# A change to a kernel

A Trainium2 kernel in raw Bass. Each change is traced through the code before it is run; then its result is given, and at the end why.

## The inputs

From the reference program:

~~~python
kernel_name = 'mk_seq_preln_d1_jaxref_r4_b1bb38'
~~~

The reference program's inputs, by name, type and shape:

~~~text
L0_attn_q_x: float32 [4, 2048, 256]
L0_attn_ln1_w: float32 [256]
L0_attn_ln1_b: float32 [256]
L0_attn_wq: float32 [256, 256]
L0_attn_bq: float32 [256]
L0_attn_wk: float32 [256, 256]
L0_attn_bk: float32 [256]
L0_attn_wv: float32 [256, 256]
L0_attn_bv: float32 [256]
L0_attn_wo: float32 [256, 256]
L0_attn_bo: float32 [256]
L0_attn_ln2_w: float32 [256]
L0_attn_ln2_b: float32 [256]
L0_attn_fc_w: float32 [256, 1024]
L0_attn_fc_b: float32 [1024]
L0_attn_proj_w: float32 [1024, 256]
L0_attn_proj_b: float32 [256]
L0_ffn_gate_w: float32 [8, 256]
L0_ffn_gate_b: float32 [8]
L0_ffn_expert_w: float32 [8, 256, 256]
L0_ffn_expert_b: float32 [8, 256]
~~~

## The kernel

This version passes the check below. Parts that the changes do not touch are left out, as marked.

~~~python
import numpy as np
from contextlib import ExitStack
import concourse.bass as bass
from concourse import mybir
BATCH, SEQ, D = 4, 2048, 256
H, HD = 16, 16
MLP = 4 * D
E = 8
TOP = 2
P = 128
NC = D // P
NM = MLP // P
T = 512
SUB = T // P
TILES = BATCH * SEQ // T
PER_BATCH = SEQ // T
RING = 4
XRING = 5
QKRING = 3
X2RING = 1
VRING = 3
SLOTS = 4
NQ = 4
QT = T // NQ
HALF = QT // 2
TB = 2
TA = 2 * TB
BLOCK = TA * H
KG = HALF // (2 * TA)
ROUNDS = 4
TERMS = ((0, 0), (1, 0), (0, 1))
EPS = 1e-5
DEN_EPS = 1e-6
LAG = {"L": -1, "DS": -1, "D1": -1, "X": -1, "DV": -1, "DQ": -1, "DK": -1, "K0": 1, "K1": 1, "VL": 1, "B0": 1, "B8": 1,
       "Y": 2, "YB": 2, "NS0": 2, "NL0": 2, "NS1": 2, "NL1": 2, "N0": 2, "N": 2, "A2": 2, "R": 2, "SA": 2, "H": 2, "J7": 3, "JA": 3, "XS": 4, "J2": 4, "Z": 4, "E": 4,
       "XL": 7, "F1": 7, "F3": 7, "F4": 7, "FX": 7, "F2": 7}
TAIL = ["DV", "DQ", "DK", "A2", "F1", "R", "B0", "F3", "F4", "SA", "H", "B8", "FX", "F2"]
HEAD_TAIL = ["XL", "E", "X", "J7", "JA", "YB", "G", "N", *TAIL]
FULL_TAIL = ["XL", "X", "J7", "JA", "YB", "E", "N", *TAIL]
MERGED = ["L", "XS", "M1", "J2", "Y", "NS0", "M2", "NL0", "K0", "DS", "Z", "M3", "NS1", "D1", "M4", "NL1", "VL", "N0", "K1"]
EARLY = ["L", "M1", "Y", "NS0", "M2", "NL0", "K0", "DS", "M3", "NS1", "D1", "M4", "NL1", "VL", "N0", "K1", "X", "J7", "JA", "YB",
         "N", "DV", "DQ", "A2", "R", "DK", "SA", "B0", "B8", "H"]
def experts(t):
    return [f"F1:{t}", f"F3:{t}", f"F4:{t}", f"FX:{t}"]
def iterations():
    yield 0, ["WV", "DS:0", "L:1", "D1:0", "X:0", "DV:0", "DS:1", "DQ:0", "L:2", "D1:1", "DK:0"]
    yield 1, ["X:1", "K0", "WS", "VL", "DV:1", "DQ:1", "DS:2", "L:3", "DK:1", "D1:2", "B0", "B8", "K1"]
    yield 2, ["K0", "Y", "B1", "NS0", "X:2", "DV:2", "B2", "NL0", "DQ:2", "B3", "NS1", "NL1", "VL", "N0", "K1",
              "DS:3", "D1:3", "DK:2", "YB", "X:3", "DV:3", "N", "DQ:3", "A2", "R", "DK:3", "SA", "B0", "B8", "H"]
    yield 3, EARLY
    for i in range(4, 7):
        yield i, [
            s for t in EARLY for s in {"L": ["L", "XS"], "Y": ["J2", "Y"], "M3": ["Z", "M3"], "YB": ["YB", "E"]}.get(t, [t])]
    for i in range(7, TILES):
        names = MERGED + (HEAD_TAIL if i % PER_BATCH == PER_BATCH - 1 else FULL_TAIL)
        yield i, [s for s in names if i < TILES - 1 or s not in ("L", "DS", "D1", "X", "DV", "DQ", "DK")]
    yield 16, ["XS", "M1", "J2", "Y", "NS0", "M2", "NL0", "K0", "Z", "M3", "NS1", "M4", "NL1", "VL", "N0", "K1", "XL",
               "J7", "JA", "YB", "E", "N", "F1", "F3", "F4", "A2", "R", "SA", "B0", "B8", "H", "FX", "F2"]
    yield 17, ["XS", "M1", "J2", "Y", "NS0", "M2", "NL0", "Z", "M3", "NS1", "M4", "NL1", "N0", "XL",
               "J7", "JA", "YB", "E", "N", "F1", "F3", "F4", "A2", "R", "SA", "H", "FX", "F2"]
    yield 18, ["XS", "C1", "J2", "C2", "Z", "C3", "C4", "XL:11", "J7", "JA", "E", "XS:15", "J2:15", "F1:11", "Z:15", "F3:11",
               "F4:11", "FX:11", "E:15", "F2:11", "G:15", "XL:12"]
    yield 19, experts(12)
    for t in range(13, TILES):
        yield t + 7, [f"F1:{t}", f"F2:{t - 1}", f"XL:{t}", *experts(t)[1:]]
    yield 23, ["F2:15"]
def of_round(r):
    return "BC" if r[0] == "M" else r[0], int(r[1]) - 1
def rounds(name):
    out = {}
    for r in range(ROUNDS):
        c, b = {
            "pw_full0": (1, 0), "pw_free0": (1, 0), "pw_full1": (1, 0), "pw_free1": (1, 0), "rest_ready": (2, 0),
            "sa_full0": (0, r % 2 == 0), "sa_free0": (0, r % 2 == 0), "sa_full1": (0, r % 2 == 0), "sa_free1": (0, r % 2 == 0),
            "sc_full": (0, r == 1), "sc_free": (0, r == 1),
        }[name]
        out.update({f"B{r + 1}": int(b), f"C{r + 1}": int(c), f"M{r + 1}": int(b) + int(c)})
    return out
INC = {
    "sa_full0": {"X": 1, "DV": 1, "DK": 1, **rounds("sa_full0")}, "sa_free0": {"X": 1, "DV": 1, "DK": 1, **rounds("sa_free0")},
    "sa_full1": {"X": 1, "DV": 1, "DK": 1, **rounds("sa_full1")}, "sa_free1": {"X": 1, "DV": 1, "DK": 1, **rounds("sa_free1")},
    "sb_full0": {"E": 1, "A2": 1}, "sb_free0": {"E": 1, "A2": 1}, "sb_full1": {"E": 1, "A2": 1}, "sb_free1": {"E": 1, "A2": 1},
    "pw_full0": {"WV": 1, "WS": 1, "DQ": 1, "F1": 1, "H": 1, "G": 1, **rounds("pw_full0")},
    "pw_free0": {"WV": 1, "WS": 1, "DQ": 1, "F1": 1, "H": 1, "G": 1, **rounds("pw_free0")},
    "pw_full1": {"DQ": 1, "F1": 1, "H": 1, **rounds("pw_full1")},
    "pw_free1": {"DQ": 1, "F1": 1, "H": 1, **rounds("pw_free1")},
    "sc_full": {"B8": 1, **rounds("sc_full")}, "sc_free": {"B8": 1, **rounds("sc_free")},
    "pj_full0": {"J7": 1, "F3": 1, "F2": 1}, "pj_free0": {"JA": 1, "F3": 1, "F2": 1},
    "pj_full1": {"J7": 1, "F3": 1, "F2": 1}, "pj_free1": {"JA": 1, "F3": 1, "F2": 1},
    "x_in": {"L": 16},
    "x2_out": {"XS": 16}, "x2_in": {"XL": 16},
    "var_ready": {"DS": 1, "A2": 1}, "rstd_ready": {"DS": 1, "A2": 1},
    "varz_ready": {"J2": 1}, "rstdz_ready": {"J2": 1},
    "xhat_ready": {"D1": 1},
    "f_ready": {"DQ": NC, "DK": NC},
    "q_out": {"DQ": 32}, "k_out": {"DK": 32}, "v_out": {"DV": 16 * 2 * SUB},
    "kq_in0": {"K0": 32 * NQ}, "kq_in1": {"K1": 32 * NQ}, "v_in": {"VL": 32 * TA},
    "nd_out": {"NS0": 16, "NS1": 16}, "num_in0": {"NL0": 48}, "num_in1": {"NL1": 48},
    "attnT_ready": {"N": 1},
    "y_ready": {"Y": 1}, "yb_ready": {"YB": 1}, "s_ready": {"P": 1, "SA": 1},
    "h_ready": {"R": 1}, "rest_ready": rounds("rest_ready"), "h_round": {"H": NC},
    "z_ready": {"Z": 1},
    "bv_ready": {"WV": 1}, "v_ready": {"DV": 2}, "pool_ready": {"G": 1}, "logit_ready": {"G": 1}, "gexp_ready": {"G": 1}, "gate_ready": {"G": 1},
    "acc_ready": {"P": 1, "F1": 2, "F4": 2},
    "out_stored": {"P": 16, "F2": 16},
    "dve_chain": {"N0": 2, "N": 3, "DS": 2, "A2": 2, "J2": 2, "G": 13},
    "xw_in": {"P": 16, "FX": 32 * E}, "x_mm": {"P": 1, "FX": 2 * E}, "x_ge": {"P": 1, "FX": 2 * E},
    "x_sum": {"P": 1, "FX": 2 * E},
    "choice_ready": {"G": 1}, "chosen_in": {"P": 16, "G": 64},
    "pool_chain": {"YB": 1},
}
PARTS = {"DQ": (0, NC), "DK": (NC, 2 * NC)}
class Place:
    def __init__(self, name, i, base, names):
        self.stage, _, t = name.partition(":")
        self.i, self.base = i, base
        self.t = int(t) if t else i - LAG[self.stage] if self.stage in LAG else None
        self.sum_pending = self.stage in ("F1", "F2") and names[0].startswith("F1") and names[1].startswith("F2")
    def at(self, name, more=0):
        return self.base[name] + more
def walk(run):
    base = {name: by.get("P", 0) for name, by in INC.items()}
    for i, names in iterations():
        for name in names:
            place = Place(name, i, base, names)
            run(place)
            base = {sem: value + INC[sem].get(place.stage, 0) for sem, value in base.items()}
def build(nc, x, wqkv, wo, fcw, pjw, gw, ew, eb, cols, rows, ident_d, mask_d, out):
    f32 = mybir.dt.float32
    f32r = mybir.dt.float32r
    ALU = mybir.AluOpType
    ACT = mybir.ActivationFunctionType
    AX = mybir.AxisListType.X
    ctx = ExitStack()
    with ctx:
        def sb(name, shape, dt=f32):
            return ctx.enter_context(nc.sbuf_tensor(name, shape, dt))
        def sem(name):
            return ctx.enter_context(nc.semaphore(name))
        w_qkv = sb("w_qkv", [P, 3, NC, D])
# ... lines 141 to 146 left out
        NCOL = 4 * NC + 3 * NC + NM
# ... lines 148 to 174 left out
        xhT = sb("xhT", [P, NC, T])
# ... lines 176 to 178 left out
        feat_v = sb("feat_v", [P, SUB, D])
# ... lines 180 to 187 left out
        bv = sb("bv", [P, D])
# ... lines 189 to 206 left out
        choice_i = ctx.enter_context(nc.sbuf_tensor("choice_i", [P, 4], mybir.dt.int32))
        ps = ctx.enter_context(nc.psum_tensor("ps", [P, NQ, 512], f32))
        sa, sb2 = [ps[:, n] for n in range(2)], [ps[:, 2 + n] for n in range(2)]
        pw = [ctx.enter_context(nc.psum_tensor(f"pw{n}", [P, 512], f32))[:, :] for n in range(2)]
        pj = [ctx.enter_context(nc.psum_tensor(f"pj{n}", [P, 512], f32)) for n in range(2)]
        qk_dram = [nc.dram_tensor(f"scratch_{n}", (QKRING, 4 * NQ, D, HALF // 2), f32, kind="Internal").ap() for n in "qk"]
        x2_dram = nc.dram_tensor("scratch_x2", (TILES, P, SUB, D), f32, kind="Internal").ap()
        v_dram = nc.dram_tensor("scratch_v", (VRING, T, D), f32, kind="Internal").ap()
        nd_dram = nc.dram_tensor("scratch_nd", (NQ, 2 * HD, H, QT), f32, kind="Internal").ap()
        S = {name: sem(name) for name in INC}
# ... lines 217 to 225 left out
        def waiter(eng):
            def wait(name, value):
                if value > 0:
                    eng.wait_ge(S[name], value)
            return wait
        def qk_bank(j):
            return (pw[j], f"pw_full{j}") if j < NC else (sa[j % NC], f"sa_full{j % NC}")
        def more_chosen(eng):
            return eng.value_load(choice_i[0:1, TOP:TOP + 1], min_val=0, max_val=1)
        @block.sync
        def _(sp):
# ... lines 237 to 244 left out
            def run(p):
# ... lines 246 to 249 left out
                    sp.dma_start(x_sb[:, p.t % XRING], x_t[p.t]).then_inc(S["x_in"], 16)
                if p.stage == "XS":
                    for u in range(2):
                        wait(f"pj_free{u}", at(f"pj_free{u}"))
                    sp.dma_start(x2_dram[p.t], x2_sb[:, p.t % X2RING]).then_inc(S["x2_out"], 16)
                if p.stage == "XL":
                    wait("x2_out", at("x2_out"))
                    wait("out_stored", at("out_stored"))
                    sp.dma_start(out_sb[:, :, :], x2_dram[p.t]).then_inc(S["x2_in"], 16)
                if p.stage == "DV":
                    wait("v_in", at("v_in", -INC["v_in"]["VL"]))
                    dst = v_dram[p.t % VRING].rearrange("(s b k g) d -> s b g k d", s=SUB, b=2, k=KG)
                    for s in range(SUB):
                        wait("v_ready", at("v_ready", s // 2 + 1))
                        for b in range(2):
                            sp.dma_start(dst[s, b], feat_v[P // 2 * b:P // 2 * (b + 1), s]).then_inc(S["v_out"], 16)
                if p.stage in ("DQ", "DK"):
                    for n, c in ((0, "q"),) if p.stage == "DQ" else ((1, "k"),):
                        for m in range(NC):
                            wait("f_ready", at("f_ready", m + 1))
                            sp.dma_start(qk_dram[n][p.t % QKRING].rearrange("u (c p) t -> c p u t", p=P)[m],
                                         fqk[:, NC * n + m].rearrange("p (u t) -> p u t", t=HALF // 2)
                                         ).then_inc(S[f"{c}_out"], 16)
                if p.stage == "VL":
                    wait("v_out", at("v_out"))
                    for v in range(2):
                        wait(f"sa_full{v}", at(f"sa_full{v}"))
                    if p.t == 0:
                        sp.wait_ge(const_done, 2)
# ... lines 279 to 282 left out
                if p.stage in ("K0", "K1"):
# ... lines 284 to 287 left out
                    for n, dst in ((0, qd), (1, kd)):
                        src = qk_dram[n][p.t % QKRING].rearrange("(j b v) (d h) t -> j b d v (h t)", b=2, v=2, h=H)
                        for j in range(NQ):
                            sp.dma_start(dst[32 * j:32 * j + HD, half].rearrange("p (v x) -> p v x", v=2), src[j, half]).then_inc(S[f"kq_in{half}"], 16)
                if p.stage in ("NS0", "NS1", "NL0", "NL1"):
                    half = int(p.stage[2])
                    part = slice(HALF * half, HALF * (half + 1))
                if p.stage in ("NS0", "NS1"):
                    for u in range(2):
                        wait(f"sa_free{u}", at(f"sa_free{u}"))
                    sp.dma_start(nd_dram.rearrange("j e h t -> (j e) h t")[:, :, part], ot[:, :, part]).then_inc(S["nd_out"], 16)
                if p.stage in ("NL0", "NL1"):
                    wait("attnT_ready", at("attnT_ready"))
                    wait("nd_out", at("nd_out"))
                    for c, dst in ((0, num[:, 0]), (1, num[:, 1]), (2, den)):
                        src = nd_dram[:, P // H * c:P // H * (c + 1)].rearrange("j e h t -> (e h) j t")
                        sp.dma_start(dst.rearrange("p (j t) -> p j t", j=NQ)[:, :, part], src[:, :, part]).then_inc(S[f"num_in{half}"], 16)
                if p.stage == "FX":
                    wait("choice_ready", at("choice_ready"))
# ... lines 307 to 319 left out
            walk(run)
            sp.wait_ge(S["out_stored"], 16 * (TILES + 1))
        @block.gpsimd
        def _(pool):
            wait = waiter(pool)
            nc.gpsimd.memset(mhalf[:, :], -0.5).then_inc(const_done, 1)
            nc.gpsimd.memset(vb[:, :, :], 1.0).then_inc(const_done, 1)
            nc.gpsimd.memset(held_act[:, :], 0.0).then_inc(const_done, 1)
            nc.gpsimd.memset(zero[:, :], 0.0).then_inc(const_done, 1)
            for j in range(NQ):
                nc.gpsimd.memset(den_eps[32 * j:32 * (j + 1)], DEN_EPS).then_inc(const_done, 1)
                pool.wait_ge(const_done, 5 + 2 * j)
                nc.gpsimd.memset(den_eps[32 * j:32 * j + HD], 0.0).then_inc(const_done, 1)
            pool.wait_ge(const_done, 4 + 2 * NQ)
            pool.wait_ge(w_in[3], 16)
            pool.sem_inc(S["s_ready"], 1)
            pool.sem_inc(S["acc_ready"], 1)
# ... lines 337 to 340 left out
            pool.sem_inc(S["chosen_in"], 16)
            def rows_of(lo):
                return row[:, lo:lo + D].unsqueeze(1).broadcast_to([P, SUB, D])
            def run(p):
                at = p.at
                if p.stage == "DS":
                    wait("var_ready", at("var_ready", 1))
                    nc.gpsimd.tensor_tensor(rs1[:, p.t % RING], var2[:, :, :],
                                            mhalf[:, :].rearrange("p (a s) -> p a s", a=2), ALU.pow).then_inc(S["rstd_ready"], 1)
                if p.stage == "DV":
                    wait("pw_free0", INC["pw_free0"]["WV"])
                    for u in range(2):
                        wait(f"sa_free{u}", at(f"sa_free{u}", 1))
                        half = feat_v[:, 2 * u:2 * u + 2]
                        nc.gpsimd.tensor_tensor(half, half, bv[:, :].unsqueeze(1).broadcast_to([P, 2, D]),
                                                ALU.add).then_inc(S["v_ready"], 1)
                if p.stage == "YB":
                    wait("y_ready", at("y_ready"))
                    for u in range(2):
                        wait(f"pj_free{u}", at(f"pj_free{u}"))
                    nc.gpsimd.tensor_tensor(x1[:, :, :], x1[:, :, :], rows_of(0), ALU.add).then_inc(S["yb_ready"], 1)
                    slot = x_sb[:, p.t % XRING]
                    nc.gpsimd.tensor_tensor(slot, slot, rows_of(D), ALU.add).then_inc(S["pool_chain"], 1)
                if p.stage == "A2":
                    wait("var_ready", at("var_ready", 1))
                    nc.gpsimd.tensor_tensor(rs[:, :], var2[:, 0], mhalf[:, 0:SUB], ALU.pow).then_inc(S["rstd_ready"], 1)
                if p.stage == "SA":
                    slot = x_sb[:, p.t % XRING]
                    wait("h_ready", at("h_ready"))
                    wait("acc_ready", at("acc_ready"))
                    wait("pool_chain", at("pool_chain"))
                    pool.sem_inc(held, 1)
                    nc.gpsimd.tensor_tensor(slot, slot, x1[:, :, :], ALU.add).then_inc(S["s_ready"], 1)
                if p.stage == "J2":
                    wait("varz_ready", at("varz_ready", 1))
                    nc.gpsimd.tensor_tensor(rsz[:, :], varz[:, :], mhalf[:, 0:SUB], ALU.pow).then_inc(S["rstdz_ready"], 1)
            walk(run)
        @block.scalar
        def _(act):
# ... lines 380 to 382 left out
            def run(p):
                at = p.at
                if p.stage == "X":
                    wait("rest_ready", at("rest_ready"))
                    wait("acc_ready", at("acc_ready"))
                    for c in range(NC):
                        wait(f"sa_full{c}", at(f"sa_full{c}", 1))
                        nc.scalar.activation(xhT[:, c], sa[c], ACT.Identity, scale=ln1w[:, c:c + 1],
                                             bias=ln1b[:, c:c + 1]).then_inc(S[f"sa_free{c}"], 1)
                if p.stage == "DV":
                    nc.scalar.activation(held_act[:, 1:2], held_act[:, 0:1], ACT.Exp)
                    wait("acc_ready", at("acc_ready"))
                    wait("v_out", at("v_out"))
                    for u in range(2):
                        wait(f"sa_full{u}", at(f"sa_full{u}", 1))
                        nc.scalar.activation(feat_v[:, 2 * u:2 * u + 2].rearrange("p s d -> p (s d)"), sa[u],
                                             ACT.Identity).then_inc(S[f"sa_free{u}"], 1)
                if p.stage in ("DQ", "DK"):
                    for j in range(*PARTS[p.stage]):
                        bank, full = qk_bank(j)
                        wait(full, at(full, 1))
                        wait("f_ready", at("f_ready", j % NC - 1))
                        nc.scalar.activation(expb[:, j % 2], bank[:, :], ACT.Exp, bias=b_qkv[:, j:j + 1])
                        nc.scalar.activation(relub[:, j % 2], bank[:, :], ACT.Relu,
                                             bias=b_qkv[:, j:j + 1]).then_inc(S[full.replace("full", "free")], 1)
                if p.stage == "H":
                    for c in range(NC):
                        wait(f"pw_full{c}", at(f"pw_full{c}", 1))
                        nc.scalar.activation(hT[:, 0, c], pw[c][:, :], ACT.Identity).then_inc(S["h_round"], 1)
                if p.stage[0] in "BCM" and p.stage not in ("B0", "B8"):
                    parts, r = of_round(p.stage)
                    for u in range(2):
                        if "C" in parts:
                            m = 2 * r + u
                            wait(f"pw_full{u}", at(f"pw_full{u}", 1))
                            if m == 0:
                                wait("acc_ready", at("acc_ready"))
                            wait("rest_ready", at("rest_ready", u - 1 if r else 0))
                            nc.scalar.activation(gelub[:, u], pw[u], ACT.Gelu, bias=b_fc[:, m:m + 1])
                            nc.scalar.activation(hidden[:, m % SLOTS, 0], pw[u], ACT.Gelu,
                                                 bias=b_fc[:, m:m + 1]).then_inc(S[f"pw_free{u}"], 1)
                        if "B" in parts and r % 2 == 0 and u == int(r == 0):
                            dst = ot[:, :, :].rearrange("p h (b v a k) -> p b v k h a", b=2, v=2, k=KG)
                            for v in range(2):
                                wait(f"sa_full{v}", at(f"sa_full{v}", 1))
                                src = sa[v].rearrange("p (k h a) -> p k h a", k=KG, h=H)
                                nc.scalar.activation(dst[:, r // 2, v], src, ACT.Identity,
                                                     bias=den_eps[:, :]).then_inc(S[f"sa_free{v}"], 1)
                if p.stage == "E":
                    for c in range(NC):
                        wait(f"sb_full{c}", at(f"sb_full{c}", 1))
                        nc.scalar.activation(zT[:, p.t % RING, c], sb2[c], ACT.Identity,
                                             accum_out=pooled[:, c, bass.ds(p.t % RING, 1)]).then_inc(S[f"sb_free{c}"], 1)
                if p.stage == "G":
                    wait("logit_ready", at("logit_ready", 1))
                    nc.scalar.activation(g8[:, EXP], g8[:, SHIFTED], ACT.Exp).then_inc(S["gexp_ready"], 1)
                    wait("acc_ready", at("acc_ready"))
                    wait("x_sum", at("x_sum"))
                    wait("choice_ready", at("choice_ready", 1))
# ... lines 442 to 446 left out
                if p.stage in ("F1", "F3"):
# ... lines 448 to 450 left out
                    if e == 0:
                        wait("v_out", at("v_out"))
                    wait("chosen_in", at("chosen_in"))
                    wait("acc_ready", at("acc_ready", -NC * e))
                    for m in range(NC):
                        name, bank = (("pw", pw[m]), ("pj", pj[m][:, :]))[e]
# ... lines 457 to 459 left out
                if p.stage == "FX":
                    more = more_chosen(act)
                    with act.If(more > 0):
                        wait("acc_ready", at("acc_ready"))
                        wait("v_out", at("v_out"))
                        with act.Fori(0, E) as e:
                            for m in range(NC):
# ... lines 467 to 473 left out
        def _(dve):
            wait = waiter(dve)
            def run(p):
                at = p.at
                links = [0]
                def link(ins):
                    links[0] += 1
                    ins.then_inc(S["dve_chain"], 1)
                    wait("dve_chain", at("dve_chain", links[0]))
                def transposed(*banks):
                    for name in banks:
                        wait(name, at(name))
                def hold():
                    nc.vector.memset(held_at[:, :], 0.0)
                def stats(src, into):
                    hold()
                    for s in range(SUB):
                        last = nc.vector.bn_stats(stat[:, s], src[:, s])
                    link(last)
                    hold()
                    for s in range(SUB):
                        last = nc.vector.bn_aggr(into[:, s], stat[:, s])
                    link(last)
                def normed(dst, src, mean, rstd):
                    for s in range(SUB):
                        last = nc.vector.tensor_scalar(dst[:, s], src[:, s], mean(s), rstd(s), ALU.subtract, ALU.mult)
                    return last
# ... lines 501 to 504 left out
                if p.stage == "DS":
# ... lines 506 to 510 left out
                    nc.vector.tensor_scalar(var2[:, 0], mv[:, :, 1], 1.0 + EPS, EPS * EPS, ALU.mult, ALU.add)
                    nc.vector.tensor_scalar(var2[:, 1], mv[:, :, 1], EPS, None, ALU.add).then_inc(S["var_ready"], 1)
                if p.stage == "D1":
                    wait("rstd_ready", at("rstd_ready"))
                    transposed("sa_full0", "sa_full1")
                    normed(xhat, x_sb[:, slot], lambda s: m1[:, s, 0:1], lambda s: r1[:, 0, s:s + 1]).then_inc(S["xhat_ready"], 1)
                if p.stage == "WV":
                    dve.wait_ge(w_in[1], 16)
                    for c in range(NC):
                        last = nc.vector.tensor_copy(pb128[:, c], b_qkv[:, 2 * NC + c:2 * NC + c + 1].broadcast_to([P, P]))
                    last.then_inc(S["bv_ready"], 1)
                    wait("pw_full0", at("pw_full0", 1))
                    nc.vector.tensor_copy(bv[:, :], pw[0][:, 0:D]).then_inc(S["pw_free0"], 1)
                if p.stage == "WS":
                    dve.wait_ge(w_in[1], 16)
                    wait("pw_full0", at("pw_full0", 1))
                    nc.vector.tensor_tensor(b_fc, b_fc, pw[0][:, 0:NM], ALU.add).then_inc(S["pw_free0"], 1)
                    for c in range(NC):
                        last = nc.vector.tensor_scalar(w_fc32[:, c], w_fc32[:, c], ln2w[:, c:c + 1], None, ALU.mult)
                    last.then_inc(fold_done, 1)
                    dve.wait_ge(fold_done, 1)
                    dve.wait_ge(w_in[3], 16)
                    dve.wait_ge(w_in[4], 16)
# ... lines 534 to 539 left out
                if p.stage in ("DQ", "DK"):
                    c = p.stage[1].lower()
                    wait(f"{c}_out", at(f"{c}_out"))
                    for j in range(*PARTS[p.stage]):
# ... lines 544 to 546 left out
                        nc.vector.scalar_tensor_tensor(fqk[:, j], expb[:, j % 2], 1.0, relub[:, j % 2],
                                                       ALU.min, ALU.add).then_inc(S["f_ready"], 1)
                def masked():
                    wait("sc_full", at("sc_full", 1))
                    for j in range(NQ):
                        last = nc.vector.tensor_tensor(am[:, j].rearrange("p (k n) -> p k n", n=BLOCK),
                                                       ps[:, j].rearrange("p (k n) -> p k n", n=BLOCK),
                                                       mask[:, 0:BLOCK].unsqueeze(1).broadcast_to([P, KG, BLOCK]), ALU.mult)
                    last.then_inc(S["sc_free"], 1)
                if p.stage == "B8":
                    masked()
# ... lines 558 to 567 left out
                if p.stage == "H":
                    for c in range(NC):
                        wait("h_round", at("h_round", c + 1))
                        nc.vector.tensor_tensor(hT[:, 1, c], pw[c][:, :], hT[:, 0, c].bitcast(f32),
                                                ALU.subtract).then_inc(S[f"pw_free{c}"], 1)
                def divided(half):
                    def part(tile):
                        return tile.rearrange("p c (j b t) -> p c j b t", j=NQ, b=2)[:, :, :, half]
                    d = part(nd[:, NC:NC + 1])[:, 0]
                    wait(f"num_in{half}", at(f"num_in{half}"))
                    link(nc.vector.reciprocal(d, d))
                    for c in range(NC):
                        n = part(num)[:, c]
                        last = nc.vector.tensor_tensor(n, n, d, ALU.mult)
                    link(last)
# ... lines 583 to 592 left out
                if p.stage == "A2":
                    wait("yb_ready", at("yb_ready"))
                    for u in range(2):
                        wait(f"sb_full{u}", at(f"sb_full{u}", 1))
                        o = x1[:, 2 * u:2 * u + 2].rearrange("p s d -> p (s d)")
                        nc.vector.tensor_tensor(o, o, sb2[u], ALU.add).then_inc(S[f"sb_free{u}"], 1)
                    for u in range(2):
                        wait(f"sb_free{u}", at(f"sb_free{u}", 1))
                    stats(x1, mv)
                    nc.vector.tensor_scalar(var2[:, 0], mv[:, :, 1], EPS, None, ALU.add).then_inc(S["var_ready"], 1)
                if p.stage == "R":
                    wait("rstd_ready", at("rstd_ready"))
                    normed(hn, x1, lambda s: mv[:, s, 0:1], lambda s: rs[:, s:s + 1]).then_inc(S["h_ready"], 1)
                if p.stage == "JA":
# ... lines 607 to 610 left out
                    for u in range(2):
                        wait(f"pj_full{u}", at(f"pj_full{u}"))
                        nc.vector.tensor_tensor(x2[:, 2 * u:2 * u + 2], pj[u][:, :].rearrange("p (s d) -> p s d", d=D),
                                                x_sb[:, p.t % XRING, 2 * u:2 * u + 2], ALU.add).then_inc(S[f"pj_free{u}"], 1)
                if p.stage == "J2":
                    x2 = x2_sb[:, p.t % X2RING]
# ... lines 617 to 625 left out
                if p.stage == "G":
# ... lines 627 to 637 left out
                    nc.vector.tensor_scalar(g8[:, SHIFTED], g8[:, LOGIT], g8[:, TOP8, 0:1], None,
                                            ALU.subtract).then_inc(S["logit_ready"], 1)
                    link(nc.vector.tensor_scalar(g8[:, CHOSEN], g8[:, LOGIT], g8[:, TOP8, 1:2], None, ALU.is_ge))
                    link(nc.vector.tensor_tensor(g8[:, RANK], g8[:, CHOSEN], row[:, 2 * D + E:2 * D + 2 * E], ALU.mult))
# ... lines 642 to 648 left out
                    nc.vector.tensor_copy(choice_i[:, 0:3], choice[:, 0:3]).then_inc(S["choice_ready"], 1)
                    wait("gexp_ready", at("gexp_ready", 1))
                    link(nc.vector.tensor_tensor(g8[:, EXP], g8[:, EXP], g8[:, CHOSEN], ALU.mult))
                    link(nc.vector.reduce_sum(gs[:, 2:3], g8[:, EXP], AX))
# ... lines 653 to 659 left out
                    link(last)
                    nc.vector.reduce_sum(gtop[:, :], g8[:, ONE:ONE + TOP], AX).then_inc(S["gate_ready"], 1)
                if p.stage == "F1":
                    wait("gate_ready", at("gate_ready"))
                    for u in range(2):
                        wait(f"pj_full{u}", at(f"pj_full{u}", int(p.sum_pending)))
                    for m in range(NC):
                        wait(f"pw_free{m}", at(f"pw_free{m}", 1))
                        nc.vector.tensor_scalar(acc[:, m], ge[:, m], gtop[:, 0:1], None, ALU.mult).then_inc(S["acc_ready"], 1)
                if p.stage == "F4":
                    for m in range(NC):
                        wait(f"pj_free{m}", at(f"pj_free{m}"))
                        wait("acc_ready", at("acc_ready", m))
                        nc.vector.scalar_tensor_tensor(acc[:, m], ge3[:, m], gtop[:, 1:2], acc[:, m],
                                                       ALU.mult, ALU.add).then_inc(S["acc_ready"], 1)
                if p.stage == "FX":
                    more = more_chosen(dve)
                    with dve.If(more > 0):
                        with dve.Fori(0, E) as e:
                            for m in range(NC):
                                dve.wait_ge(S["x_ge"], at("x_ge", 2 * e + m + 1))
                                nc.vector.scalar_tensor_tensor(acc[:, m], ge[:, m], g8[:, REST, bass.ds(e, 1)], acc[:, m],
                                                               ALU.mult, ALU.add).then_inc(S["x_sum"], 1)
                    with dve.Else():
                        dve.sem_inc(S["x_sum"], 2 * E)
                if p.stage == "F2":
                    wait("x2_in", at("x2_in"))
                    for u in range(2):
                        wait(f"pj_full{u}", at(f"pj_full{u}", 1))
                        o = out_sb[:, 2 * u:2 * u + 2]
                        nc.vector.tensor_tensor(o, pj[u][:, :].rearrange("p (s d) -> p s d", d=D), o,
                                                ALU.add).then_inc(S[f"pj_free{u}"], 1)
            walk(run)
        @block.tensor
        def _(pe):
# ... lines 695 to 698 left out
            def run(p):
                at = p.at
                def empty(name, *more):
                    for c in range(2):
                        wait(f"{name}_free{c}", at(f"{name}_free{c}", *more))
                def transposed(bank, src, c):
                    for s in range(SUB):
                        last = nc.tensor.transpose(bank[:, P * s:P * (s + 1)], src[:, s, P * c:P * (c + 1)], ident[:, :])
                    return last
                def transposes(name, banks, src):
                    for c in range(NC):
                        wait(f"{name}_free{c}", at(f"{name}_free{c}"))
                        transposed(banks[c], src, c).then_inc(S[f"{name}_full{c}"], 1)
                def expert(bank, w, m):
                    for c in range(NC):
                        last = nc.tensor.matmul(bank, w[:, c, P * m:P * (m + 1)], zT[:, p.t % RING, c],
                                                start=(c == 0), stop=(c == NC - 1))
                    return last
                if p.stage == "WS":
                    for n in range(5, 9):
                        pe.wait_ge(w_in[n], 16)
                    wait("pw_free0", at("pw_free0"))
                    for n in range(NM):
                        for c in range(NC):
                            last = nc.tensor.matmul(pw[0][:, n:n + 1], w_fc32[:, c, P * n:P * (n + 1)], ln2b[:, c:c + 1],
                                                    start=(c == 0), stop=(c == NC - 1))
                    last.then_inc(S["pw_full0"], 1)
                if p.stage == "WV":
                    wait("bv_ready", at("bv_ready", 1))
                    for c in range(NC):
                        last = nc.tensor.matmul(pw[0][:, P * c:P * (c + 1)], pb128[:, c], ident[:, :], start=True, stop=True)
                    last.then_inc(S["pw_full0"], 1)
                if p.stage == "X":
                    wait("xhat_ready", at("xhat_ready"))
                    transposes("sa", sa, xhat)
                    features_copied[:] = [at(f"sa_free{c}", 1) for c in range(NC)]
                if p.stage in ("DV", "DQ", "DK"):
                    if p.t == 0 and p.stage == "DV":
                        pe.wait_ge(w_in[2], 16)
                    for c in range(NC):
                        wait(f"sa_free{c}", features_copied[c])
                if p.stage == "DV":
                    for u in range(2):
                        wait(f"sa_free{u}", at(f"sa_free{u}"))
                        for s in range(2):
                            for c in range(NC):
                                last = nc.tensor.matmul(sa[u][:, D * s:D * (s + 1)], xhT[:, c, P * (2 * u + s):P * (2 * u + s + 1)], w_qkv[:, 2, c],
                                                        start=(c == 0), stop=(c == NC - 1))
                        last.then_inc(S[f"sa_full{u}"], 1)
                if p.stage in PARTS:
                    for j in range(*PARTS[p.stage]):
                        bank, full = qk_bank(j)
                        free = full.replace("full", "free")
                        wait(free, at(free))
                        for c in range(NC):
                            last = nc.tensor.matmul(bank, w_qkv[:, j // NC, c, P * (j % NC):P * (j % NC + 1)],
                                                    xhT[:, c], start=(c == 0), stop=(c == NC - 1))
                        last.then_inc(S[full], 1)
                def scores(b, part):
                    wait("sc_free", at("sc_free"))
                    for k in range(KG // 2 * part, KG // 2 * (part + 1)):
                        for v in range(2):
                            for j in range(NQ):
                                rows = slice(32 * j, 32 * j + HD)
                                cols = slice(BLOCK * KG * v + k, BLOCK * KG * (v + 1), KG)
                                last = nc.tensor.matmul(ps[BLOCK * v:BLOCK * (v + 1), j, BLOCK * k:BLOCK * (k + 1)],
                                                        kd[rows, b, cols], qd[rows, b, cols], start=True, stop=True)
                    if part:
                        last.then_inc(S["sc_full"], 1)
                def weighted(b):
                    wait("sc_free", at("sc_free"))
                    for k in range(KG):
                        for v in range(2):
                            rows = slice(BLOCK * v, BLOCK * (v + 1))
                            cols = slice(BLOCK * k, BLOCK * (k + 1))
                            for j in range(NQ):
                                last = nc.tensor.matmul(sa[v][32 * j:32 * j + 32, cols], vb[rows, KG * (2 * j + b) + k],
                                                        am[rows, j, cols], start=True, stop=True)
                            if k == KG - 1:
                                last.then_inc(S[f"sa_full{v}"], 1)
                def down(m):
                    for u in range(2):
# ... lines 781 to 791 left out
                def up(m):
                    bank = m % 2
                    wait(f"pw_free{bank}", at(f"pw_free{bank}"))
                    if m == 0:
                        wait("h_round", at("h_round"))
                        for c in range(NC):
                            wait(f"pw_free{c}", at(f"pw_free{c}"))
                    order = [(a, b, c) for a, cb in ((0, (0, 1)), (1, (0,))) for c in range(NC) for b in cb]
                    for n, (a, b, c) in enumerate(order):
                        last = nc.tensor.matmul(pw[bank], w_fc[:, b, c, P * m:P * (m + 1)], hT[:, a, c],
                                                start=(n == 0), stop=(n == len(order) - 1))
                    last.then_inc(S[f"pw_full{bank}"], 1)
# ... lines 804 to 807 left out
                    scores(0, 0)
                elif p.stage == "B8":
                    scores(0, 1)
                elif p.stage[0] in "BCM" and p.stage not in ("B0", "B8"):
                    parts, r = of_round(p.stage)
                    if "C" in parts:
                        up(2 * r)
                    if "B" in parts and r == 1:
                        empty("sa")
                        wait("kq_in1", at("kq_in1"))
                        scores(1, 0)
                    if "C" in parts and r:
                        wait("rest_ready", at("rest_ready"))
                        down(2 * r - 1)
                    if "B" in parts and r == 1:
                        scores(1, 1)
                    if "B" in parts and r == 2:
                        weighted(1)
                    if "C" in parts:
# ... lines 827 to 839 left out
                if p.stage == "A2":
# ... lines 841 to 843 left out
                    for u in range(2):
                        wait(f"sb_free{u}", at(f"sb_free{u}"))
                        for s in range(2):
                            for c in range(NC):
                                lo = P * (2 * u + s)
                                for n, (a, b) in enumerate(TERMS):
                                    last = nc.tensor.matmul(sb2[u][:, D * s:D * (s + 1)], attnT[:, a, c, lo:lo + P],
                                                            w_o[:, b, c], start=(c == 0 and n == 0),
                                                            stop=(c == NC - 1 and n == len(TERMS) - 1))
                        last.then_inc(S[f"sb_full{u}"], 1)
                if p.stage == "H":
                    wait("h_ready", at("h_ready"))
# ... lines 856 to 859 left out
                if p.stage == "G":
                    wait("pool_ready", at("pool_ready", 1))
                    wait("pw_free0", at("pw_free0"))
                    for c in range(NC):
                        last = nc.tensor.matmul(pw[0][:, 0:E], pb128[:, c], w_g[:, c], start=(c == 0), stop=(c == NC - 1))
# ... lines 865 to 884 left out
                if p.stage == "F2":
                    wait("acc_ready", at("acc_ready", -NC if p.sum_pending else 0))
                    for u in range(2):
                        wait(f"pj_free{u}", at(f"pj_free{u}"))
# ... lines 889 to 895 left out
def kernel(**inputs):
# ... lines 897 to 899 left out
    def chunks(w):
        return np.moveaxis(w.reshape(-1, P, *w.shape[1:]), 1, 0)
    def heads_inner(w):
        return np.swapaxes(w.reshape(*w.shape[:-1], H, HD), -1, -2).reshape(w.shape)
    arrays = {
# ... lines 905 to 914 left out
        "rows": np.tile(np.concatenate([get["attn_bo"], get["attn_proj_b"], get["ffn_gate_b"],
# ... lines 916 to 921 left out
    for name, a in arrays.items():
        a = np.ascontiguousarray(a)
        maps[f"in_{name}"] = a
        args.append(nc.dram_tensor(f"in_{name}", a.shape, mybir.dt.from_np(a.dtype), kind="ExternalInput").ap())
    out = nc.dram_tensor("out", (BATCH * SEQ, D), mybir.dt.float32, kind="ExternalOutput").ap()
# ... lines 927 to 930 left out
~~~

## The check

Each version is built for the chip and then run in the instruction-level simulator with its race detector on. The run must end, and the outputs must be finite and agree with the reference within bounds. A version can fail by a data race, a semaphore race, a deadlock, NaN or inf, wrong values, a read of memory that it has not written, or a refusal by the build. The simulator fills memory that was never written with NaN and refuses most reads of bytes that still belong to an earlier tile.

## Change 1, to the kernel above

~~~diff
--- before.py
+++ after.py
@@ -31,29 +31,29 @@
 TERMS = ((0, 0), (1, 0), (0, 1))
 EPS = 1e-5
 DEN_EPS = 1e-6
-LAG = {"L": -1, "DS": -1, "D1": -1, "X": -1, "DV": -1, "DQ": -1, "DK": -1, "K0": 1, "K1": 1, "VL": 1, "B0": 1, "B8": 1,
+LAG = {"L": -1, "DS": -1, "D1": -1, "X": -1, "DV": -1, "VS": -1, "DQ": -1, "DK": -1, "K0": 1, "K1": 1, "VL": 1, "B0": 1, "B8": 1,
        "Y": 2, "YB": 2, "NS0": 2, "NL0": 2, "NS1": 2, "NL1": 2, "N0": 2, "N": 2, "A2": 2, "R": 2, "SA": 2, "H": 2, "J7": 3, "JA": 3, "XS": 4, "J2": 4, "Z": 4, "E": 4,
        "XL": 7, "F1": 7, "F3": 7, "F4": 7, "FX": 7, "F2": 7}
-TAIL = ["DV", "DQ", "DK", "A2", "F1", "R", "B0", "F3", "F4", "SA", "H", "B8", "FX", "F2"]
+TAIL = ["DV", "VS", "DQ", "DK", "A2", "F1", "R", "B0", "F3", "F4", "SA", "H", "B8", "FX", "F2"]
 HEAD_TAIL = ["XL", "E", "X", "J7", "JA", "YB", "G", "N", *TAIL]
 FULL_TAIL = ["XL", "X", "J7", "JA", "YB", "E", "N", *TAIL]
 MERGED = ["L", "XS", "M1", "J2", "Y", "NS0", "M2", "NL0", "K0", "DS", "Z", "M3", "NS1", "D1", "M4", "NL1", "VL", "N0", "K1"]
 EARLY = ["L", "M1", "Y", "NS0", "M2", "NL0", "K0", "DS", "M3", "NS1", "D1", "M4", "NL1", "VL", "N0", "K1", "X", "J7", "JA", "YB",
-         "N", "DV", "DQ", "A2", "R", "DK", "SA", "B0", "B8", "H"]
+         "N", "DV", "VS", "DQ", "A2", "R", "DK", "SA", "B0", "B8", "H"]
 def experts(t):
     return [f"F1:{t}", f"F3:{t}", f"F4:{t}", f"FX:{t}"]
 def iterations():
-    yield 0, ["WV", "DS:0", "L:1", "D1:0", "X:0", "DV:0", "DS:1", "DQ:0", "L:2", "D1:1", "DK:0"]
-    yield 1, ["X:1", "K0", "WS", "VL", "DV:1", "DQ:1", "DS:2", "L:3", "DK:1", "D1:2", "B0", "B8", "K1"]
-    yield 2, ["K0", "Y", "B1", "NS0", "X:2", "DV:2", "B2", "NL0", "DQ:2", "B3", "NS1", "NL1", "VL", "N0", "K1",
-              "DS:3", "D1:3", "DK:2", "YB", "X:3", "DV:3", "N", "DQ:3", "A2", "R", "DK:3", "SA", "B0", "B8", "H"]
+    yield 0, ["WV", "DS:0", "L:1", "D1:0", "X:0", "DV:0", "VS:0", "DS:1", "DQ:0", "L:2", "D1:1", "DK:0"]
+    yield 1, ["X:1", "K0", "VL", "K1", "DV:1", "L:3", "DQ:1", "DS:2", "VS:1", "DK:1", "D1:2", "B0", "B8"]
+    yield 2, ["X:2", "DV:2", "Y", "B1", "NS0", "DQ:2", "B2", "NL0", "WS", "DS:3", "D1:3", "B3", "NS1", "N0", "DK:2", "K0", "NL1",
+              "VS:2", "X:3", "DV:3", "YB", "N", "VL", "VS:3", "DQ:3", "A2", "R", "K1", "DK:3", "SA", "B0", "B8", "H"]
     yield 3, EARLY
     for i in range(4, 7):
         yield i, [
             s for t in EARLY for s in {"L": ["L", "XS"], "Y": ["J2", "Y"], "M3": ["Z", "M3"], "YB": ["YB", "E"]}.get(t, [t])]
     for i in range(7, TILES):
         names = MERGED + (HEAD_TAIL if i % PER_BATCH == PER_BATCH - 1 else FULL_TAIL)
-        yield i, [s for s in names if i < TILES - 1 or s not in ("L", "DS", "D1", "X", "DV", "DQ", "DK")]
+        yield i, [s for s in names if i < TILES - 1 or s not in ("L", "DS", "D1", "X", "DV", "VS", "DQ", "DK")]
     yield 16, ["XS", "M1", "J2", "Y", "NS0", "M2", "NL0", "K0", "Z", "M3", "NS1", "M4", "NL1", "VL", "N0", "K1", "XL",
                "J7", "JA", "YB", "E", "N", "F1", "F3", "F4", "A2", "R", "SA", "B0", "B8", "H", "FX", "F2"]
     yield 17, ["XS", "M1", "J2", "Y", "NS0", "M2", "NL0", "Z", "M3", "NS1", "M4", "NL1", "N0", "XL",
@@ -77,9 +77,9 @@
         out.update({f"B{r + 1}": int(b), f"C{r + 1}": int(c), f"M{r + 1}": int(b) + int(c)})
     return out
 INC = {
-    "sa_full0": {"X": 1, "DV": 1, "DK": 1, **rounds("sa_full0")}, "sa_free0": {"X": 1, "DV": 1, "DK": 1, **rounds("sa_free0")},
-    "sa_full1": {"X": 1, "DV": 1, "DK": 1, **rounds("sa_full1")}, "sa_free1": {"X": 1, "DV": 1, "DK": 1, **rounds("sa_free1")},
-    "sb_full0": {"E": 1, "A2": 1}, "sb_free0": {"E": 1, "A2": 1}, "sb_full1": {"E": 1, "A2": 1}, "sb_free1": {"E": 1, "A2": 1},
+    "sa_full0": {"X": 1, "DK": 1, **rounds("sa_full0")}, "sa_free0": {"X": 1, "DK": 1, **rounds("sa_free0")},
+    "sa_full1": {"X": 1, "DK": 1, **rounds("sa_full1")}, "sa_free1": {"X": 1, "DK": 1, **rounds("sa_free1")},
+    "sb_full0": {"DV": 1, "E": 1, "A2": 1}, "sb_free0": {"DV": 1, "E": 1, "A2": 1}, "sb_full1": {"DV": 1, "E": 1, "A2": 1}, "sb_free1": {"DV": 1, "E": 1, "A2": 1},
     "pw_full0": {"WV": 1, "WS": 1, "DQ": 1, "F1": 1, "H": 1, "G": 1, **rounds("pw_full0")},
     "pw_free0": {"WV": 1, "WS": 1, "DQ": 1, "F1": 1, "H": 1, "G": 1, **rounds("pw_free0")},
     "pw_full1": {"DQ": 1, "F1": 1, "H": 1, **rounds("pw_full1")},
@@ -93,14 +93,14 @@
     "varz_ready": {"J2": 1}, "rstdz_ready": {"J2": 1},
     "xhat_ready": {"D1": 1},
     "f_ready": {"DQ": NC, "DK": NC},
-    "q_out": {"DQ": 32}, "k_out": {"DK": 32}, "v_out": {"DV": 16 * 2 * SUB},
+    "q_out": {"DQ": 32}, "k_out": {"DK": 32}, "v_out": {"VS": 16 * 2 * SUB},
     "kq_in0": {"K0": 32 * NQ}, "kq_in1": {"K1": 32 * NQ}, "v_in": {"VL": 32 * TA},
     "nd_out": {"NS0": 16, "NS1": 16}, "num_in0": {"NL0": 48}, "num_in1": {"NL1": 48},
     "attnT_ready": {"N": 1},
     "y_ready": {"Y": 1}, "yb_ready": {"YB": 1}, "s_ready": {"P": 1, "SA": 1},
     "h_ready": {"R": 1}, "rest_ready": rounds("rest_ready"), "h_round": {"H": NC},
     "z_ready": {"Z": 1},
-    "bv_ready": {"WV": 1}, "v_ready": {"DV": 2}, "pool_ready": {"G": 1}, "logit_ready": {"G": 1}, "gexp_ready": {"G": 1}, "gate_ready": {"G": 1},
+    "bv_ready": {"WV": 1},  "pool_ready": {"G": 1}, "logit_ready": {"G": 1}, "gexp_ready": {"G": 1}, "gate_ready": {"G": 1},
     "acc_ready": {"P": 1, "F1": 2, "F4": 2},
     "out_stored": {"P": 16, "F2": 16},
     "dve_chain": {"N0": 2, "N": 3, "DS": 2, "A2": 2, "J2": 2, "G": 13},
@@ -256,11 +256,11 @@
                     wait("x2_out", at("x2_out"))
                     wait("out_stored", at("out_stored"))
                     sp.dma_start(out_sb[:, :, :], x2_dram[p.t]).then_inc(S["x2_in"], 16)
-                if p.stage == "DV":
+                if p.stage == "VS":
                     wait("v_in", at("v_in", -INC["v_in"]["VL"]))
                     dst = v_dram[p.t % VRING].rearrange("(s b k g) d -> s b g k d", s=SUB, b=2, k=KG)
                     for s in range(SUB):
-                        wait("v_ready", at("v_ready", s // 2 + 1))
+                        wait(f"sb_free{s // 2}", at(f"sb_free{s // 2}"))
                         for b in range(2):
                             sp.dma_start(dst[s, b], feat_v[P // 2 * b:P // 2 * (b + 1), s]).then_inc(S["v_out"], 16)
                 if p.stage in ("DQ", "DK"):
@@ -347,13 +347,6 @@
                     wait("var_ready", at("var_ready", 1))
                     nc.gpsimd.tensor_tensor(rs1[:, p.t % RING], var2[:, :, :],
                                             mhalf[:, :].rearrange("p (a s) -> p a s", a=2), ALU.pow).then_inc(S["rstd_ready"], 1)
-                if p.stage == "DV":
-                    wait("pw_free0", INC["pw_free0"]["WV"])
-                    for u in range(2):
-                        wait(f"sa_free{u}", at(f"sa_free{u}", 1))
-                        half = feat_v[:, 2 * u:2 * u + 2]
-                        nc.gpsimd.tensor_tensor(half, half, bv[:, :].unsqueeze(1).broadcast_to([P, 2, D]),
-                                                ALU.add).then_inc(S["v_ready"], 1)
                 if p.stage == "YB":
                     wait("y_ready", at("y_ready"))
                     for u in range(2):
@@ -391,12 +384,6 @@
                                              bias=ln1b[:, c:c + 1]).then_inc(S[f"sa_free{c}"], 1)
                 if p.stage == "DV":
                     nc.scalar.activation(held_act[:, 1:2], held_act[:, 0:1], ACT.Exp)
-                    wait("acc_ready", at("acc_ready"))
-                    wait("v_out", at("v_out"))
-                    for u in range(2):
-                        wait(f"sa_full{u}", at(f"sa_full{u}", 1))
-                        nc.scalar.activation(feat_v[:, 2 * u:2 * u + 2].rearrange("p s d -> p (s d)"), sa[u],
-                                             ACT.Identity).then_inc(S[f"sa_free{u}"], 1)
                 if p.stage in ("DQ", "DK"):
                     for j in range(*PARTS[p.stage]):
                         bank, full = qk_bank(j)
@@ -521,6 +508,14 @@
                     last.then_inc(S["bv_ready"], 1)
                     wait("pw_full0", at("pw_full0", 1))
                     nc.vector.tensor_copy(bv[:, :], pw[0][:, 0:D]).then_inc(S["pw_free0"], 1)
+                if p.stage == "DV":
+                    wait("acc_ready", at("acc_ready"))
+                    wait("v_out", at("v_out"))
+                    for u in range(2):
+                        wait(f"sb_full{u}", at(f"sb_full{u}", 1))
+                        nc.vector.tensor_tensor(feat_v[:, 2 * u:2 * u + 2], sb2[u].rearrange("p (s d) -> p s d", d=D),
+                                                bv[:, :].unsqueeze(1).broadcast_to([P, 2, D]),
+                                                ALU.add).then_inc(S[f"sb_free{u}"], 1)
                 if p.stage == "WS":
                     dve.wait_ge(w_in[1], 16)
                     wait("pw_full0", at("pw_full0", 1))
@@ -739,12 +734,12 @@
                         wait(f"sa_free{c}", features_copied[c])
                 if p.stage == "DV":
                     for u in range(2):
-                        wait(f"sa_free{u}", at(f"sa_free{u}"))
+                        wait(f"sb_free{u}", at(f"sb_free{u}"))
                         for s in range(2):
                             for c in range(NC):
-                                last = nc.tensor.matmul(sa[u][:, D * s:D * (s + 1)], xhT[:, c, P * (2 * u + s):P * (2 * u + s + 1)], w_qkv[:, 2, c],
+                                last = nc.tensor.matmul(sb2[u][:, D * s:D * (s + 1)], xhT[:, c, P * (2 * u + s):P * (2 * u + s + 1)], w_qkv[:, 2, c],
                                                         start=(c == 0), stop=(c == NC - 1))
-                        last.then_inc(S[f"sa_full{u}"], 1)
+                        last.then_inc(S[f"sb_full{u}"], 1)
                 if p.stage in PARTS:
                     for j in range(*PARTS[p.stage]):
                         bank, full = qk_bank(j)
@@ -814,6 +809,7 @@
                         up(2 * r)
                     if "B" in parts and r == 1:
                         empty("sa")
+                        empty("sb")
                         wait("kq_in1", at("kq_in1"))
                         scores(1, 0)
                     if "C" in parts and r:
~~~

### Trace

1. The diff in order.
 - `LAG`, `TAIL`, `EARLY`, the filter at the last tile: new stage `VS` after `DV`.
 - Iterations 0 to 2 are reordered. In 1, `K1` moves early and `WS` leaves. In 2, `X:2, DV:2` move to the front, before `Y, B1`, and `WS`, `K0`, `VL`, `K1` move later.
 - `INC`: `DV` moves from `sa_*` to `sb_*`. `v_out` is counted by `VS`. `v_ready` goes.
 - sync: the `feat_v` stores are under `VS` and wait for `sb_free{s//2}`.
 - gpsimd: the bias add goes. scalar: the copy from `sa` goes.
 - vector: new `DV` adds `sb2[u]` and `bv` into `feat_v`.
 - tensor: `DV` writes `sb2[u]`; round 2 gains `empty("sb")`.

2. Counts of the new semaphore users. PE at DV waits `sb_free{u}` at base, then increments `sb_full{u}` by 1. DVE waits `at(..., 1)` and increments `sb_free{u}` by 1. `INC` has `DV: 1` for all four. For DV:0 the values are 0, 1, 1; for DV:1 they are 1, 2, 2. VS:0 then waits `sb_free` 1, VS:1 waits 2, VS:2 waits 3. No `E` or `A2` lies between a DV and its VS in iterations 0 to 2. The counts agree.

3. Is the new operand set legal? `nc.vector.tensor_tensor(feat_v, sb2[u], bv, add)` has one PSUM input and one SBUF input and writes fp32 to SBUF. The Trainium skill's PSUM page allows VectorE one PSUM tensor input. `sb2[u].rearrange("p (s d) -> p s d", d=D)` gives [128, 2, 256], matching the other two. Legal.

4. Is `bv` complete before DVE reads it? It is written by DVE in `WV`. The skill warns that a same-engine read after write needs a semaphore. Between them lies DS:0, whose `dve_chain` allowance of 2 matches `stats`, with `link(last)` waiting for a later DVE instruction's completion. D1:0 also waits on `rstd_ready`, which follows `var_ready` from a later DVE instruction. VectorE is a strict FIFO, so `bv` has landed. Closed.

5. Is `feat_v` reused too soon? DVE waits `v_out` at base: 0 for DV:0, 128 for DV:1, 256 for DV:2, 384 for DV:3. VS:0, VS:1, VS:2 are issued on sync before those DVs. ACT in F1 waits `v_out` at F1, and VS comes before F1 in `TAIL`. The wait on `acc_ready` moved along with the write. Closed.

6. `v_dram` ring of 3. VS:3 writes slot 0 and needs VL of tile 0. In iteration 2 `VL` (t=1) precedes VS:3, so the base is 256, and minus 128 gives 128, tile 0 loaded. VS:1 and VS:2 wait 0 and use fresh slots 1 and 2. In iteration i from 3 on, VS writes tile i+1 and waits for VL up to i-2. Closed.

7. `qk_dram` ring of 3. K1 for tile 0 reads slot 0, and DQ:3 overwrites it in iteration 2. PE reaches DQ:3 after B2, which waits `kq_in1`. K1 for tile 1 reads slot 1, which DQ:4 overwrites in iteration 3 after M2. K0's and K1's own waits are left out. No fault visible.

8. `xhT` reuse: X:2 on ACT waits `sa_full{c}` for X:2's transposes, which PE issues after DK:1. X:3 follows DK:2. Matmuls complete in order. Closed.

9. `WS` in iteration 2: it follows DQ:2 on `pw[0]` and precedes DQ:3, with `pw_full0` and `pw_free0` in the same stage order on PE and DVE. The first `H` and the first `M1` come later. No cycle seen.

10. The PSUM banks shared with the scores. `sa` is `ps[:, 0:2]` and `sb2` is `ps[:, 2:4]`. `scores` writes `ps[..., j, ...]` for j = 0 to 3, all four banks. `masked()` on DVE waits `sc_full`, reads `ps[:, j]` for the four j and increments `sc_free`. So any later write of `sa` or `sb2` needs `sc_free`. Does each writer have it?

11. The tail of iteration 1 is now `DK:1, D1:2, B0, B8`, and iteration 2 begins `X:2, DV:2, Y, B1`. PE thus issues scores(0,0), scores(0,1) with `sc_full` to 1, then X:2. Its waits are `wait("xhat_ready", at("xhat_ready"))` and, in `transposes`, `wait(f"sa_free{c}", at(...))`.
 - `xhat_ready` at X:2 is 3, from D1:0, D1:1, D1:2. DVE runs D1:2 before B8's `masked()`, so the value says nothing about `masked()`.
 - `sa_free0` at X:2: X:0, DK:0, X:1, DK:1, that is 4. Those are ACT increments, all earlier than the scores. `B0` and `B8` add nothing to `sa_free`.
 - `sc_free` is not waited for: in PE it stands in `scores` and `weighted` only.

12. Could an earlier PE wait imply it? `scores(0, 1)` waits `sc_free` at base 0 in B8, so no wait at all. Lines 804 to 807, before scores(0,0), are left out, but they run before the scores exist and cannot wait for their reader. So PE can write `ps[:, 0]` with the transposes of X:2 as soon as the scores are issued, while DVE is only starting its read of `ps[:, 0]` after `sc_full`. That is a write after read between two engines that nothing orders, and TensorE and VectorE in one bank and quadrant.

13. DV:2 next. PE waits `features_copied` (X:2's copies by ACT) and `sb_free{u}` at 2, reached by DV:0 and DV:1, both before B0. It then writes `ps[:, 2]` and `ps[:, 3]`, which `masked()` reads last. ACT's copies depend on X:2's transposes alone, so this is unordered too. The DV:2 reader on DVE comes after `masked()` in queue order, but that does not hold back the PE write.

14. How did the old order avoid it? Iteration 2 had `K0, Y, B1` before X:2, and a round that calls `weighted` waits `sc_free`; the call for half 0 is in left-out lines, but `weighted` itself prints that wait. From iteration 3 on, `M1` comes first again after `B8`, before X. Only iteration 2 is exposed.

15. The added `empty("sb")` in round 2 orders scores(1,·) after the DVE read of DV:2. It protects the opposite direction and does not reach step 11.

16. Weighing: the counts, rings and operands hold, and no cycle of waits appears. The missing edge from B8's `masked()` to X:2's transposes, and to DV:2's matmuls, exists on every schedule. Wrong values could follow, but the race detector would meet the unordered pair first. The forecast is a data race on the `ps` banks at the start of iteration 2.

Verdict before the run: it fails with a data race (chance of passing: 6 in 100).

### Result

The version failed with a data race.

~~~text
PsumBankConflict: PSUM bank conflict (core 0): PE WRITE(ps) and the earlier DVE READ(ps) both use PSUM bank 0, partitions 0-31, and nothing orders them: the earlier instruction is DVE instruction #67 and engine PE is only synchronized with DVE instructions through #66.
Prior Instruction I-4396 : DVE TensorTensor wait:S[sc_full]>=1 out=[dt.float32@am_set:[[2048, 128], [1, 512]]] in=[dt.float32@ps_set:[[2048, 128], [1, 512]], dt.float32@mask_set:[[64, 128], [0, 8], [1, 64]]] op=AluOpType.mult 
Current Instruction I-7846 :  PE Matmult wait:S[sa_free0]>=4 out=[dt.float32@ps_set:[[2048, 128], [1, 128]]] in=[dt.float32@ident_set:[[128, 128], [1, 128]], dt.float32@xhat_set:[[1024, 128], [1, 128]]] start_tensor_calc=True stop_tensor_calc=True is_transpose=True tile_size=(128, 128) tile_position=(0, 0) 
~~~

## Trying a fix

Step 11 found this fault. DVE #67 is the `masked()` multiply of `B8` reading `ps` bank 0. PE enters X:2 on `sa_free0` at 4, which predates the scores. PE must wait for `sc_free` at 1 before the transposes; that also precedes the DV:2 writes of step 13.

~~~diff
--- before.py
+++ after.py
@@ -726,4 +726,5 @@
                 if p.stage == "X":
                     wait("xhat_ready", at("xhat_ready"))
+                    wait("sc_free", at("sc_free"))
                     transposes("sa", sa, xhat)
                     features_copied[:] = [at(f"sa_free{c}", 1) for c in range(NC)]
~~~

At X:2 the base of `sc_free` is 1, from `B8`, so `masked()` has read all four banks before PE writes `sa` or, later, `sb2`. X:0 and X:1 wait for nothing. Later X stages wait for a count that `weighted(1)` already waited for. The reader needs only `sc_full`, which PE gave earlier, so no cycle appears. The remaining risk is a second fault from moving `WS`, `K0`, `VL` or `K1`, whose waits are partly left out. Chance of passing: 82 in 100.

The patched version passed the check.

The run confirms that the added `sc_free` wait orders `masked()` before X:2's transposes, and DV:2's matmuls follow in PE's queue; the patched version was not run on a chip. It cures the fault. It gives up the overlap of X:2's transposes with the mask reads. Over banks 0 and 1 that overlap was the race; the reads of banks 2 and 3 must be over before DV:2's matmuls in any case. The forecast's "needs only `sc_full`" leaves out DVE's queue, where `D1:2` stands first; no cycle follows.

## Why change 1 failed

The rule is in the message and in the Trainium skill's PSUM page: two engines on one bank and quadrant need an order. Before the change, `"Y", "B1"` stood between `B8` and X:2, and the `sc_free` wait of `weighted` protected the banks, likely through a left-out call for half 0. A chip could be harmed too: a TensorE write meeting a VectorE read raises `PSUM_COLLISION` and mostly gives the reader wrong data.

The trace in hindsight. The forecast was right. Steps 11 and 12 decided it. Step 13 is false in "ACT's copies depend on X:2's transposes alone": they also wait `acc_ready` at 1, which gpsimd's initial `sem_inc` supplies, so its conclusion stands. Step 1 is false in "Iterations 0 to 2 are reordered": iteration 0 only gains `VS:0` after `DV:0`, which changes nothing in the forecast. The second pair, DV:2 against the reads of `ps[:, 2]` and `ps[:, 3]`, was not reported; the patched version orders it through the new wait. Step 11's claim that `sc_free` stands in `scores` and `weighted` only, and step 14's account of the old B1, rest partly on left-out lines. Steps 7 and 9 left `qk_dram` and `WS` open; the patched version keeps both orders and passes the check.

To carry over. When stages are reordered in a kernel whose PSUM banks serve several producers under different semaphores, check for each bank that the next writer is ordered after the bank's last reader, whichever stage that reader belongs to. A wait on that reader's semaphore gives the order, and so does an earlier wait that implies it; the free count of the writer's own buffer need not.
